# A change to a kernel

A Trainium2 kernel in raw Bass. Each change is traced through the code before it is run; then its result is given, and at the end why.

## The inputs

From the reference program:

~~~python
kernel_name = 'mk_adaln_ffn_d2_seqx_r8_55b6e7'
~~~

The reference program's inputs, by name, type and shape:

~~~text
x: float32 [128, 32, 512]
itok_B_2_6: int32 [128]
itok_B_4_50: int32 [128]
L0_cond_W_gate: float32 [1376, 512]
L0_cond_W_up: float32 [1376, 512]
L0_cond_W_down: float32 [512, 1376]
L0_cond_A_gate: float32 [1, 16, 16, 512]
L0_cond_B_gate: float32 [1, 16, 1376, 16]
L0_cond_A_up: float32 [1, 16, 16, 512]
L0_cond_B_up: float32 [1, 16, 1376, 16]
L0_cond_A_down: float32 [1, 16, 16, 1376]
L0_cond_B_down: float32 [1, 16, 512, 16]
L0_ffn_weight: float32 [512, 512]
L0_ffn_bias: float32 [512]
L1_cond_A: float32 [64, 512, 16]
L1_cond_B: float32 [64, 16, 512]
L1_ffn_lora_A: float32 [8, 16, 512]
L1_ffn_lora_B: float32 [8, 512, 16]
L1_ffn_W: float32 [512, 512]
L1_ffn_bias: float32 [512]
L1_ffn_lora_weights: float32 [8]
~~~

## The kernel

This version passes the check below. Parts that the changes do not touch are left out, as marked.

~~~python
from contextlib import ExitStack
import numpy as np
import concourse.bass as bass
from concourse import mybir
BATCH, SEQ, H = 128, 32, 512
F = 1376
RANK = 16
R0, R1 = 16, 64
N_LORA = 8
P = 128
TOKENS = BATCH * SEQ
G = TOKENS // P
GB = P // SEQ
KC = H // P
CHUNKS = [(1024, 352), (0, 512), (512, 512)]
BLOCKS = [(f, min(P, F - f)) for f in range(0, F, P)]
NBLK = len(BLOCKS)
CHUNK_BLOCKS = [range(8, 11), range(0, 4), range(4, 8)]
NC = len(CHUNKS)
T_AT = CHUNKS[0][1]
RING_LAG = [0, -1, 1]
QUAD = P // 4
ACT_SLOT = [0, 1, 0]
ACTT_SLOT = [0, 4, 0]
B_HALF = [0, 0, 1]
AW = KC * 2 * RANK
ADW = NBLK * RANK
GR = GB * RANK
GW = F + 2 * GR
GU_BANK = [(0, 1), (2, 0), (1, 2)]
MW = H + GR
MH = MW // 2
# ... lines 33 to 35 left out
ROWS_RING = 3
# ... lines 37 to 39 left out
ALU = mybir.AluOpType
ACT = mybir.ActivationFunctionType
def constants():
    p = np.arange(P)
    ident = np.eye(P, dtype=np.float32)
    own = (p[:, None] // SEQ == np.arange(GR)[None, :] // RANK) * np.float32(LORA0_SCALE)
    own_tok = np.concatenate([own, own], axis=1).astype(np.float32)
    own_row = (p[:, None] % GR // RANK == p[None, :] // SEQ).astype(np.float32)
    idx = np.zeros((P, GB + 2), np.float32)
    for b in range(GB):
        idx[:, b] = RANK * ((p % GR) // RANK == b)
    idx[:, GB] = p % RANK
    idx[:, GB + 1] = p
    return np.concatenate([ident, own_tok, own_row, idx], axis=1).astype(np.float32)
CONST_W = 3 * P + GB + 2
def build_adaln_ffn(nc, xT, x, wgu, signT, wd, bd, btab, atab, la, lbT, lw, w1T, a1, b1tab,
                    bias0, bias1, id0, id1, consts, sb_table, c_table, out):
    ctx = ExitStack()
    with ctx:
        base = (nc.sbuf_base + 31) // 32 * 32
        cursor = [base]
        def place(name, shape, dtype, at=None):
            n = 4 * int(np.prod(shape[1:]))
            n = (n + 31) // 32 * 32
            if at is None:
                at = cursor
            t = nc.alloc_sbuf_tensor_at(name, shape, dtype, offset=at[0])
            at[0] += n
            return t
        wg_at = cursor[0]
        wg_sb = place("wg_sb", [P, 2, KC, GW], f32r)
        wu_at = cursor[0]
        wu_sb = place("wu_sb", [P, 2, KC, F], f32r)
# ... lines 73 to 76 left out
        xT_sb = place("xT_sb", [P, KC, 2, P], f32r)
# ... lines 78 to 84 left out
        x_sb = place("x_sb", [P, H], f32)
        x1T_sb = place("x1T_sb", [P, KC, 2, P], f32r)
        act_sb = place("act_sb", [P, 2, 512], f32)
        actT_raw = place("actT_raw", [P, 4, P], f32)
        actT_sb = place("actT_sb", [P, 8, 2, P], f32r)
        td_own = place("td_own", [P, 2, GR], f32)
        tdT_sb = place("tdT_sb", [P, 2, P], f32r)
        t1_part = place("t1_part", [GR, P], f32)
        t1_sum = place("t1_sum", [P, P], f32)
        t1_sb = place("t1_sb", [P, 2, P], f32r)
        row_raw = place("row_raw", [P, H], f32)
        sbd_raw, c_raw = row_raw[0:GR, :], row_raw[GR:P, :]
        sbd_sb = place("sbd_sb", [P, H], f32r)
        c_sb = place("c_sb", [P, H], f32r)
        b1_raw = place("b1_raw", [P, GB, KC * RANK], f32)
        b1_sb = place("b1_sb", [P, KC, 2, GB, RANK], f32r)
        loop_end = cursor[0]
        bias_sb = place("bias_sb", [P, 2, H], f32)
# ... lines 103 to 110 left out
        ident = const_sb[:, 0:P]
# ... lines 112 to 116 left out
        def in_place(name, shape, at):
            whole = nc.alloc_sbuf_tensor_at(name + "_raw", shape, f32, offset=at[0])
            return whole, place(name + "_lo", shape, f32r, at)
# ... lines 120 to 141 left out
        assert loop_at[0] <= loop_end, (loop_at[0], loop_end)
        wd_hi = nc.alloc_sbuf_tensor_at("wd_hi", [P, KC, F], f32r, offset=wu_at)
        def bank(name):
            return ctx.enter_context(nc.psum_tensor(name, [P, 512], f32))
        gu_ps = [bank("gu0_ps"), bank("gu1_ps"), bank("gu2_ps")]
        y_ps = [bank("y0_ps"), bank("y1_ps")]
        actT_ps, x1T_ps, mix_ps = bank("actT_ps"), bank("x1T_ps"), bank("mix_ps")
        t1_ps, tdT_ps, tT_ps = mix_ps[:, 0:2 * P], mix_ps[:, 0:P], mix_ps[:, 2 * P:4 * P]
        out_ps = x1T_ps
        ring_ps = [y_ps[0], y_ps[1], actT_ps, x1T_ps]
        def sem(name):
            return ctx.enter_context(nc.semaphore(name))
        names = ("const_in", "bias_in", "id_in", "sign_in", "bd_in", "la_in", "lb_in", "w1_in",
                 "sign_done", "wd_hi", "wd_lo", "bd_hi", "bd_lo", "la_hi", "la_lo", "lb_scaled", "lb_hi", "lb_lo",
                 "ids_done", "dve_step", "down_mm", "down_hi", "down_lo", "sbd_mm", "sbd_out", "weff_mm", "weff_sum",
                 "weff_hi", "weff_lo", "a1_hi", "a1_lo", "c_mm", "c_out", "w_hi", "w_lo", "silu_ready")
        S = {n: sem("pro_" + n) for n in names}
        a1_in = [sem(f"pro_a1_in{k}") for k in range(2)]
        wd_in = [sem(f"pro_wd_in{k}") for k in range(KC)]
        wg_in = [sem(f"pro_wg_in{k}") for k in range(KC)]
        wu_in = [sem(f"pro_wu_in{k}") for k in range(KC)]
        rows_free = [sem(f"pro_rows_free{k}") for k in range(ROWS_RING)]
        names = ("xT_in", "xT_hi", "xT_lo", "x_in", "x_biased", "gate_mm", "up_mm", "silu_done", "act_done",
                 "act_tr", "turned", "actT_hi", "actT_lo", "down_mm", "a_in", "a_hi", "a_lo", "ad_hi", "ad_lo", "t_mm",
                 "t_masked", "t_tr", "tT_hi", "tT_lo", "td_masked", "td_tr", "tdT_hi", "tdT_lo", "y_mm", "x1_done",
                 "x1_tr", "x1T_hi", "x1T_lo", "x1_biased", "b1_in", "b1_hi", "b1_lo", "t1_mm", "t1_added", "t1_masked",
                 "t1_hi", "t1_lo", "c_in", "c_hi", "c_lo", "out_mm", "out_done", "stored", "b_in0", "b_in1", "b_hi", "b_lo",
                 "sbd_in", "sbd_hi", "sbd_lo", "idx")
        L = {n: sem(n) for n in names}
        block = ctx.enter_context(nc.Block())
        def after(engine, semaphore, count):
            if not isinstance(count, int) or count > 0:
                engine.wait_ge(semaphore, count)
        def hi(t):
            return t.bitcast(f32)
        def b_rows(c):
            return slice(B_HALF[c] * GR, (B_HALF[c] + 1) * GR)
        def b_rows_lo(c):
            return slice((1 - B_HALF[c]) * GR, (2 - B_HALF[c]) * GR)
        def rows_stored(engine):
            for k in range(ROWS_RING):
                engine.wait_ge(rows_free[k], 16 * len(range(k, 10, ROWS_RING)))
        @block.sync
        def _(sp):
            sp.dma_start(la_raw[:], la).then_inc(S["la_in"], 16)
# ... lines 187 to 193 left out
            def load_a(g):
                after(sp, L["ad_lo"], g)
                for b in range(GB):
                    at = nc.values_load(idx_feat[0:1, 0, bass.ds(g * GB + b, 1)], engines=[mybir.EngineType.SP],
                                        min_val=0, max_val=(R0 - 1) * P,
                                        skip_runtime_bounds_check_because="the ids are clamped on the chip")
                    sp.dma_start(a_raw[:, b, :], atab[bass.ds(at, P), :]).then_inc(L["a_in"], 16)
            def load_b1(g):
                after(sp, L["b1_lo"], g)
                for b in range(GB):
                    at = nc.values_load(idx_feat[0:1, 1, bass.ds(g * GB + b, 1)], engines=[mybir.EngineType.SP],
                                        min_val=0, max_val=(R1 - 1) * P,
                                        skip_runtime_bounds_check_because="the ids are clamped on the chip")
                    sp.dma_start(b1_raw[:, b, :], b1tab[bass.ds(at, P), :]).then_inc(L["b1_in"], 16)
# ... lines 208 to 227 left out
            def load_xT(g):
                after(sp, L["xT_lo"], g)
                sp.dma_start(xT_raw[:], xT[bass.ds(g * P, P), :].rearrange("p (k t) -> p k t", k=KC)
                             ).then_inc(L["xT_in"], 16)
            def load_x(g):
                after(sp, L["stored"], 16 * g)
                sp.dma_start(x_sb[:], x[bass.ds(g * P, P), :]).then_inc(L["x_in"], 16)
            def store(g):
                sp.wait_ge(L["out_done"], g + 1)
                sp.dma_start(out[bass.ds(g * P, P), :], x_sb[:]).then_inc(L["stored"], 16)
# ... lines 238 to 255 left out
        def _(pool):
# ... lines 257 to 261 left out
            def gather(dst, index, table, signal):
                nc.gpsimd.indirect_dma_start(
                    out=dst, out_offset=None, in_=table,
                    in_offset=bass.IndirectOffsetOnAxis(ap=index, axis=0)).then_inc(signal, 16)
            def rows_of_step(g, prev, nxt):
                n = 0
                for to, ids, at in ((row_sb, 0, g), (row_c, 1, prev), (row_b, 0, nxt)):
                    if at is not None:
                        nc.gpsimd.tensor_copy(to, idx_rows[:, ids, bass.ds(at, 1)]).then_inc(L["idx"], 1)
                        n += 1
                pool.wait_ge(L["idx"], n)
                pool.sem_clear(L["idx"])
            def index(to, row):
                nc.gpsimd.tensor_tensor(to, row, zero, ALU.add).then_inc(L["idx"], 1)
                pool.wait_ge(L["idx"], 1)
                pool.sem_clear(L["idx"])
            def gather_sbd(g):
                after(pool, L["sbd_lo"], g)
                index(now_sb, row_sb)
                gather(sbd_raw, now_sb[0:GR, :], sb_table, L["sbd_in"])
            def gather_c(g):
                after(pool, L["c_lo"], g)
                index(now_c, row_c)
                gather(c_raw, now_c[0:GR, :], c_table, L["c_in"])
            def gather_b(g, c):
                after(pool, L["b_lo"], (g - 1) * NC + 2 if c == 0 else g * NC + (1 if c == 1 else 0))
                index(now_b[c], row_b)
                gather(b_raw[b_rows(c), 0:2 * CHUNKS[c][1]], now_b[c][0:GR, :], btab[c], L[("b_in0", "b_in1")[B_HALF[c]]])
            def add_bias0(g):
                pool.wait_ge(L["x_in"], 16 * g + 16)
                nc.gpsimd.tensor_tensor(x_sb[:], x_sb[:], bias_sb[:, 0, :], ALU.add).then_inc(L["x_biased"], 1)
            def add_bias1(g):
                pool.wait_ge(L["x1_tr"], g + 1)
                nc.gpsimd.tensor_tensor(x_sb[:], x_sb[:], bias_sb[:, 1, :], ALU.add).then_inc(L["x1_biased"], 1)
            def split_xT(g):
                pool.wait_ge(L["xT_hi"], g + 1)
                nc.gpsimd.tensor_tensor(xT_sb[:, :, 1, :], xT_raw[:], hi(xT_sb[:, :, 0, :]), ALU.subtract
                                        ).then_inc(L["xT_lo"], 1)
            def step(g, prev, nxt):
                rows_of_step(g, prev, nxt)
                if prev is not None:
                    gather_c(prev)
                if nxt is not None:
                    gather_b(nxt, 0)
                if prev is not None:
                    add_bias0(prev)
                if nxt is not None:
                    gather_b(nxt, 2)
                if g is not None:
                    gather_sbd(g)
                if nxt is not None:
                    gather_b(nxt, 1)
                if prev is not None:
                    add_bias1(prev)
                if nxt is not None:
                    split_xT(nxt)
            pool.dma_start(bias_sb[:, 0, :], bias0.to_broadcast([P, H])).then_inc(S["bias_in"], 16)
            pool.dma_start(bias_sb[:, 1, :], bias1.to_broadcast([P, H])).then_inc(S["bias_in"], 16)
            rows_of_step(None, None, 0)
            pool.wait_ge(S["sbd_mm"], 2)
            gather_b(0, 0)
            gather_b(0, 2)
            split_xT(0)
            gather_b(0, 1)
            pool.wait_ge(S["down_mm"], NBLK)
            rows_stored(pool)
            pool.wait_ge(S["bias_in"], 32)
            step(0, None, 1)
            with pool.Fori(1, G - 1) as g:
                step(g, g - 1, g + 1)
            step(G - 1, G - 2, None)
            step(None, G - 1, None)
        @block.scalar
        def _(act):
            def copy(o, i):
                return nc.scalar.copy(o, i)
            def split_xT(g):
                act.wait_ge(L["xT_in"], 16 * g + 16)
                after(act, L["up_mm"], g * NC)
                copy(xT_sb[:, :, 0, :], xT_raw[:]).then_inc(L["xT_hi"], 1)
            def split_a(g):
                act.wait_ge(L["a_in"], 16 * GB * g + 16 * GB)
                after(act, L["t_mm"], g)
                copy(wg_a[:, 0], a_raw[:, :, 0:AW].rearrange("p b (k r) -> p b k r", k=KC)).then_inc(L["a_hi"], 1)
            def split_ad(g):
                act.wait_ge(L["a_in"], 16 * GB * g + 16 * GB)
                after(act, L["down_mm"], g * NC)
                copy(down_a[:, 0], a_raw[:, :, AW:].rearrange("p b (n r) -> p b n r", n=NBLK)).then_inc(L["ad_hi"], 1)
            def split_b(g, c):
                if c == 2:
                    act.wait_ge(L["b_in1"], 16 * g + 16)
                else:
                    act.wait_ge(L["b_in0"], 32 * g + 16 * (c + 1))
                after(act, L["up_mm"], (g - 1) * NC + c + 1)
                copy(b_sb[c][b_rows(c), :], b_raw[b_rows(c), 0:2 * CHUNKS[c][1]]).then_inc(L["b_hi"], 1)
            def split_sbd(g):
                act.wait_ge(L["sbd_in"], 16 * g + 16)
                after(act, L["y_mm"], g)
                copy(sbd_sb[0:GR, :], sbd_raw).then_inc(L["sbd_hi"], 1)
            def split_b1(g):
                act.wait_ge(L["b1_in"], 16 * GB * g + 16 * GB)
                after(act, L["t1_mm"], g)
                copy(b1_sb[:, :, 0, :, :].rearrange("p k b r -> p b k r"),
                     b1_raw[:].rearrange("p b (k r) -> p b k r", k=KC)).then_inc(L["b1_hi"], 1)
            def split_c(g):
                act.wait_ge(L["c_in"], 16 * g + 16)
                after(act, L["out_mm"], g)
                copy(c_sb[GR:P, :], c_raw).then_inc(L["c_hi"], 1)
            def silu(g, c):
                w = CHUNKS[c][1]
                act.wait_ge(L["gate_mm"], g * NC + c + 1)
                if c == 2:
                    act.wait_ge(L["act_tr"], g + 1)
                else:
                    after(act, L["turned"], 2 * g - c)
                nc.scalar.activation(act_sb[:, ACT_SLOT[c], 0:w], gu_ps[GU_BANK[c][0]][:, 0:w], ACT.Silu
                                     ).then_inc(L["silu_done"], 1)
            def split_actT(g, c):
                n = len(CHUNK_BLOCKS[c])
                if c == 0:
                    act.wait_ge(L["act_tr"], g + 1)
                else:
                    act.wait_ge(L["turned"], 2 * g + c)
                after(act, L["down_mm"], g * NC + RING_LAG[c])
                turned = actT_ps[:, 0:n * P].rearrange("p (n t) -> p n t", n=n) if c == 0 else actT_raw[:]
                copy(actT_sb[:, ACTT_SLOT[c]:ACTT_SLOT[c] + n, 0, :], turned).then_inc(L["actT_hi"], 1)
            def split_t(g):
                act.wait_ge(L["t_tr"], g + 1)
                after(act, L["up_mm"], g * NC)
                copy(tT_sb[:, 0, :, :], tT_ps.rearrange("p (u t) -> p u t", u=2)).then_inc(L["tT_hi"], 1)
            def split_td(g):
                act.wait_ge(L["td_tr"], g + 1)
                after(act, L["y_mm"], g)
                copy(tdT_sb[:, 0, :], tdT_ps).then_inc(L["tdT_hi"], 1)
            def split_x1(g):
                act.wait_ge(L["x1_tr"], g + 1)
                after(act, L["t1_mm"], g)
                copy(x1T_sb[:, :, 0, :], x1T_ps[:].rearrange("p (k t) -> p k t", k=KC)).then_inc(L["x1T_hi"], 1)
            def split_up(c):
                f, w = CHUNKS[c]
                for k in range(KC):
                    act.wait_ge(wu_in[k], 16)
                    copy(wu_sb[:, 0, k, f:f + w], wu_raw[:, k, f:f + w]).then_inc(S["w_hi"], 1)
            def split_t1(g):
                act.wait_ge(L["t1_masked"], g + 1)
                after(act, L["out_mm"], g)
                copy(t1_sb[:, 0, :], t1_sum[:]).then_inc(L["t1_hi"], 1)
            def step(g, prev, nxt):
                if g is not None:
                    split_b(g, 1)
                    split_b(g, 2)
                if prev is not None:
                    split_b1(prev)
                    split_sbd(prev)
                if g is not None:
                    split_t(g)
                if prev is not None:
                    split_actT(prev, 2)
                if g is not None:
                    silu(g, 0)
                if prev is not None:
                    split_c(prev)
                if g is not None:
                    silu(g, 1)
                    split_actT(g, 0)
                if prev is not None:
                    split_td(prev)
                if g is not None:
                    split_ad(g)
                if nxt is not None:
                    split_b(nxt, 0)
                if g is not None:
                    silu(g, 2)
                if prev is not None:
                    split_x1(prev)
                if nxt is not None:
                    split_a(nxt)
                if g is not None:
                    split_actT(g, 1)
                if nxt is not None:
                    split_xT(nxt)
                if prev is not None:
                    split_t1(prev)
            act.wait_ge(S["la_in"], 16)
            copy(la_hi[:], la_raw[:]).then_inc(S["la_hi"], 1)
            act.wait_ge(S["lb_scaled"], 1)
            copy(lb_hi[:], lb_raw[:]).then_inc(S["lb_hi"], 1)
            def split_a1(n):
                act.wait_ge(a1_in[n // 4], 16)
                after(act, S["c_mm"], n - A1_RING + 1)
                copy(a1_hi[:, n % A1_RING, :, :], a1_raw[:, n, :, :]).then_inc(S["a1_hi"], 1)
            def split_wd(k):
                act.wait_ge(wd_in[k], 16)
                copy(wd_hi[:, k, :], wd_raw[:, k, :]).then_inc(S["wd_hi"], 1)
            def rows_slot(n):
                after(act, rows_free[n % ROWS_RING], 16 * (n // ROWS_RING))
                return rows_out[:, n % ROWS_RING, :]
            for k in range(KC):
                act.wait_ge(S["weff_sum"], k + 1)
                copy(weff_hi[:, k, :], weff_raw[:, k, :]).then_inc(S["weff_hi"], 1)
                if k == 2:
                    split_a1(0)
# ... lines 464 to 481 left out
            for n, (_, m) in enumerate(BLOCKS):
                act.wait_ge(S["down_mm"], n + 1)
                copy(down_sb[0:m, n, 0, 0:H], ring_ps[(KC + 10 + n) % 4][0:m, :]).then_inc(S["down_hi"], 1)
                if n < KC:
                    act.wait_ge(wg_in[n], 16)
                    copy(wg_sb[:, 0, n, 0:F], wg_raw[:, n, 0:F]).then_inc(S["w_hi"], 1)
                if n == 4:
                    split_xT(0)
# ... lines 490 to 492 left out
                if n == 7:
                    act.wait_ge(S["const_in"], 16)
                    nc.scalar.activation(mix_ps[:, 0:1], ident[:, 0:1], ACT.Silu).then_inc(S["silu_ready"], 1)
            split_up(0)
            rows_stored(act)
            split_up(1)
            split_up(2)
            step(0, None, 1)
            with act.Fori(1, G - 1) as g:
                step(g, g - 1, g + 1)
            step(G - 1, G - 2, None)
            step(None, G - 1, None)
        @block.vector
        def _(dve):
            def lo(o, whole, high):
                return nc.vector.tensor_tensor(o, whole, hi(high), ALU.subtract)
            steps = [0]
            def link(instruction):
                steps[0] += 1
                instruction.then_inc(S["dve_step"], 1)
                dve.wait_ge(S["dve_step"], steps[0])
            def split_a(g):
                dve.wait_ge(L["a_hi"], g + 1)
                lo(wg_a[:, 1], a_raw[:, :, 0:AW].rearrange("p b (k r) -> p b k r", k=KC), wg_a[:, 0]
                   ).then_inc(L["a_lo"], 1)
            def split_ad(g):
                dve.wait_ge(L["ad_hi"], g + 1)
                lo(down_a[:, 1], a_raw[:, :, AW:].rearrange("p b (n r) -> p b n r", n=NBLK), down_a[:, 0]
                   ).then_inc(L["ad_lo"], 1)
            def split_b(g, c):
                dve.wait_ge(L["b_hi"], g * NC + c + 1)
                lo(b_sb[c][b_rows_lo(c), :], b_raw[b_rows(c), 0:2 * CHUNKS[c][1]], b_sb[c][b_rows(c), :]
                   ).then_inc(L["b_lo"], 1)
            def split_sbd(g):
                dve.wait_ge(L["sbd_hi"], g + 1)
                lo(sbd_sb[GR:, :], sbd_raw, sbd_sb[0:GR, :]).then_inc(L["sbd_lo"], 1)
            def split_b1(g):
                dve.wait_ge(L["b1_hi"], g + 1)
                lo(b1_sb[:, :, 1, :, :].rearrange("p k b r -> p b k r"),
                   b1_raw[:].rearrange("p b (k r) -> p b k r", k=KC),
                   b1_sb[:, :, 0, :, :].rearrange("p k b r -> p b k r")).then_inc(L["b1_lo"], 1)
            def split_c(g):
                dve.wait_ge(L["c_hi"], g + 1)
                lo(c_sb[0:GR, :], c_raw, c_sb[GR:P, :]).then_inc(L["c_lo"], 1)
            def gated(g, c):
                w = CHUNKS[c][1]
                dve.wait_ge(L["up_mm"], g * NC + c + 1)
                dve.wait_ge(L["silu_done"], g * NC + c + 1)
                a = act_sb[:, ACT_SLOT[c], 0:w]
                nc.vector.tensor_tensor(a, a, gu_ps[GU_BANK[c][1]][:, 0:w], ALU.mult).then_inc(L["act_done"], 1)
            def turn(g, c, quads, last):
                if 0 in quads:
                    dve.wait_ge(L["act_done"], g * NC + c + 1)
                a = act_sb[:, ACT_SLOT[c], :].rearrange("p (n f) -> p n f", n=4)
                for q in quads:
                    for r in range(4):
                        op = nc.vector.transpose(actT_raw[r * QUAD:(r + 1) * QUAD, :, q * QUAD:(q + 1) * QUAD],
                                                 a[q * QUAD:(q + 1) * QUAD, :, r * QUAD:(r + 1) * QUAD])
                if last:
                    op.then_inc(L["turned"], 1)
            def split_actT(g, c):
                n, at = len(CHUNK_BLOCKS[c]), ACTT_SLOT[c]
                dve.wait_ge(L["actT_hi"], g * NC + c + 1)
                turned = actT_ps[:, 0:n * P].rearrange("p (n t) -> p n t", n=n) if c == 0 else actT_raw[:]
                lo(actT_sb[:, at:at + n, 1, :], turned, actT_sb[:, at:at + n, 0, :]).then_inc(L["actT_lo"], 1)
            def own_t(g):
                dve.wait_ge(L["t_mm"], g + 1)
                after(dve, L["t_tr"], g)
                t = gu_ps[0][:, T_AT:T_AT + 2 * GR].rearrange("p (b u r) -> p u b r", b=GB, u=2)
                for d in range(2):
                    last = nc.vector.tensor_tensor(t_own[:, :, d, :].rearrange("p u (b r) -> p u b r", b=GB), t,
                                                   own_tok.rearrange("p (u b r) -> p u b r", u=2, b=GB), ALU.mult)
                last.then_inc(L["t_masked"], 1)
            def split_t(g):
                dve.wait_ge(L["tT_hi"], g + 1)
                lo(tT_sb[:, 1, :, :], tT_ps.rearrange("p (u t) -> p u t", u=2), tT_sb[:, 0, :, :]
                   ).then_inc(L["tT_lo"], 1)
            def own_td(g):
                dve.wait_ge(L["down_mm"], g * NC + NC)
                after(dve, L["td_tr"], g)
                for d in range(2):
                    last = nc.vector.tensor_tensor(td_own[:, d, :], y_ps[1][:, H - MH:MH], own_tok[:, 0:GR], ALU.mult)
                last.then_inc(L["td_masked"], 1)
            def split_td(g):
                dve.wait_ge(L["tdT_hi"], g + 1)
                lo(tdT_sb[:, 1, :], tdT_ps, tdT_sb[:, 0, :]).then_inc(L["tdT_lo"], 1)
            def add_y(g):
                dve.wait_ge(L["y_mm"], g + 1)
                dve.wait_ge(L["x_biased"], g + 1)
                nc.vector.tensor_tensor(x_sb[:, 0:MH], x_sb[:, 0:MH], y_ps[0][:, 0:MH], ALU.add)
                nc.vector.tensor_tensor(x_sb[:, MH:H], x_sb[:, MH:H], y_ps[1][:, 0:H - MH],
                                        ALU.add).then_inc(L["x1_done"], 1)
            def split_x1(g):
                dve.wait_ge(L["x1T_hi"], g + 1)
                lo(x1T_sb[:, :, 1, :], x1T_ps[:].rearrange("p (k t) -> p k t", k=KC), x1T_sb[:, :, 0, :]
                   ).then_inc(L["x1T_lo"], 1)
            def split_up(c):
                f, w = CHUNKS[c]
                for k in range(KC):
                    dve.wait_ge(S["w_hi"], KC + c * KC + k + 1)
                    lo(wu_sb[:, 1, k, f:f + w], wu_raw[:, k, f:f + w], wu_sb[:, 0, k, f:f + w]
                       ).then_inc(S["w_lo"], 1)
            def own_t1(g):
                dve.wait_ge(L["t1_mm"], g + 1)
                nc.vector.tensor_copy(t1_part[:], t1_ps[0:GR, 0:P]).then_inc(L["t1_added"], 1)
                dve.wait_ge(L["t1_added"], 3 * g + 1)
                nc.vector.tensor_tensor(t1_part[:], t1_part[:], t1_ps[0:GR, P:2 * P], ALU.add).then_inc(L["t1_added"], 1)
                dve.wait_ge(L["t1_added"], 3 * g + 2)
                nc.vector.tensor_tensor(t1_part[:], t1_part[:], t1_ps[GR:P, 0:P], ALU.add).then_inc(L["t1_added"], 1)
                dve.wait_ge(L["t1_added"], 3 * g + 3)
                for d in range(2):
                    last = nc.vector.tensor_tensor(t1_sum[d * GR:(d + 1) * GR, :], t1_part[:], own_row[0:GR, :], ALU.mult)
                last.then_inc(L["t1_masked"], 1)
            def split_t1(g):
                dve.wait_ge(L["t1_hi"], g + 1)
                lo(t1_sb[:, 1, :], t1_sum[:], t1_sb[:, 0, :]).then_inc(L["t1_lo"], 1)
            def add_out(g):
                dve.wait_ge(L["out_mm"], g + 1)
                dve.wait_ge(L["x1_biased"], g + 1)
                nc.vector.tensor_tensor(x_sb[:], x_sb[:], out_ps[:], ALU.add).then_inc(L["out_done"], 1)
            def step(g, prev, nxt):
                if prev is not None:
                    turn(prev, 2, (2,), False)
                if g is not None:
                    own_t(g)
                if prev is not None:
                    turn(prev, 2, (3,), True)
                if g is not None:
                    split_b(g, 1)
                    split_t(g)
                if prev is not None:
                    split_actT(prev, 2)
                    split_b1(prev)
                if g is not None:
                    gated(g, 0)
                    split_b(g, 2)
                if prev is not None:
                    split_sbd(prev)
                    own_td(prev)
                if g is not None:
                    split_actT(g, 0)
                if prev is not None:
                    split_td(prev)
                if g is not None:
                    split_ad(g)
                if nxt is not None:
                    split_b(nxt, 0)
                if g is not None:
                    gated(g, 1)
                if prev is not None:
                    add_y(prev)
                if g is not None:
                    turn(g, 1, range(4), True)
                if prev is not None:
                    split_x1(prev)
                if g is not None:
                    split_actT(g, 1)
                if nxt is not None:
                    split_a(nxt)
                if prev is not None:
                    split_c(prev)
                if g is not None:
                    gated(g, 2)
                if prev is not None:
                    own_t1(prev)
                    split_t1(prev)
                if g is not None:
                    turn(g, 2, (0, 1), False)
                if prev is not None:
                    add_out(prev)
            dve.wait_ge(S["lb_in"], 32)
            link(nc.vector.tensor_scalar(lw_sb[:, 1:2], lw_sb[:, 0:1], LORA1_SCALE, None, ALU.mult))
            nc.vector.tensor_scalar(lb_raw[:], lb_raw[:], lw_sb[:, 1:2], None, ALU.mult).then_inc(S["lb_scaled"], 1)
            dve.wait_ge(S["la_hi"], 1)
            lo(la_lo[:], la_raw[:], la_hi[:]).then_inc(S["la_lo"], 1)
            dve.wait_ge(S["lb_hi"], 1)
            lo(lb_lo[:], lb_raw[:], lb_hi[:]).then_inc(S["lb_lo"], 1)
            def split_a1(n):
                dve.wait_ge(S["a1_hi"], n + 1)
                lo(a1_lo[:, n, :, :], a1_raw[:, n, :, :], a1_hi[:, n % A1_RING, :, :]).then_inc(S["a1_lo"], 1)
            dve.wait_ge(S["w1_in"], 16)
            for k in range(KC + 1):
# ... lines 675 to 678 left out
                if k > 0:
                    dve.wait_ge(S["weff_hi"], k)
                    lo(weff_lo[:, k - 1, :], weff_raw[:, k - 1, :], weff_hi[:, k - 1, :]).then_inc(S["weff_lo"], 1)
                if k == KC - 1:
                    split_a1(0)
# ... lines 684 to 705 left out
            for k in range(KC):
                dve.wait_ge(S["wd_hi"], k + 1)
                lo(wd_lo[:, k, :], wd_raw[:, k, :], wd_hi[:, k, :]).then_inc(S["wd_lo"], 1)
            for n, (_, m) in enumerate(BLOCKS):
                dve.wait_ge(S["down_hi"], n + 1)
                lo(down_sb[0:m, n, 1, 0:H], ring_ps[(KC + 10 + n) % 4][0:m, :], down_sb[0:m, n, 0, 0:H]
                   ).then_inc(S["down_lo"], 1)
                if n < KC:
                    dve.wait_ge(S["w_hi"], n + 1)
                    lo(wg_sb[:, 1, n, 0:F], wg_raw[:, n, 0:F], wg_sb[:, 0, n, 0:F]).then_inc(S["w_lo"], 1)
                if n == 4:
                    split_a(0)
                if n == 5:
                    split_b(0, 0)
            split_up(0)
            split_up(1)
            split_up(2)
            step(0, None, 1)
            with dve.Fori(1, G - 1) as g:
                step(g, g - 1, g + 1)
            step(G - 1, G - 2, None)
            step(None, G - 1, None)
        @block.tensor
        def _(pe):
            def product(o, terms, signal, start=True, stop=True, check=True):
                for n, (w, m) in enumerate(terms):
                    last = nc.tensor.matmul(o, w, m, start=start and n == 0, stop=stop and n == len(terms) - 1,
                                            skip_group_check=not check)
                return last.then_inc(signal, 1) if signal is not None else last
            THREE = ((0, 0), (0, 1), (1, 0))
            def first(g):
                return isinstance(g, int) and g == 0
            def gate(g, c):
# ... lines 739 to 745 left out
                    w += 2 * GR
                elif c == 1:
                    after(pe, L["act_done"], g * NC)
                else:
                    pe.wait_ge(L["act_done"], g * NC + 1)
                last = product(gu_ps[GU_BANK[c][0]][:, 0:w], [(xT_sb[:, k, a, :], wg_sb[:, b, k, f:f + w])
                                                             for k in range(KC) for a, b in THREE], None)
                if c == 0:
                    last.then_inc(L["t_mm"], 1)
            def up(g, c):
                f, w = CHUNKS[c]
                if first(g):
                    pe.wait_ge(S["w_lo"], KC + (c + 1) * KC)
                after(pe, L["silu_done"], g * NC + c)
                product(gu_ps[GU_BANK[c][1]][:, 0:w], [(xT_sb[:, k, a, :], wu_sb[:, b, k, f:f + w])
                                                       for k in range(KC) for a, b in THREE], None)
            def lora(g, c, u):
                w = CHUNKS[c][1]
                if c == 0 and u == 0:
                    pe.wait_ge(L["tT_lo"], g + 1)
                if u == 0:
                    pe.wait_ge(L["b_lo"], g * NC + c + 1)
                product(gu_ps[GU_BANK[c][u]][:, 0:w], [(tT_sb[:, a, u, :], b_sb[c][:, u * w:(u + 1) * w])
                                                       for a in range(2)],
                        L[("gate_mm", "up_mm")[u]], start=False, check=False)
            def t_transpose(g):
                if first(g):
                    pe.wait_ge(S["silu_ready"], 1)
                pe.wait_ge(L["t_masked"], g + 1)
                after(pe, L["tT_lo"], g)
                for u in range(2):
                    last = nc.tensor.transpose(tT_ps[:, u * P:(u + 1) * P],
                                               t_own[:, u, :, :].rearrange("p d r -> p (d r)"), ident)
                last.then_inc(L["t_tr"], 1)
            def act_transpose(g, c):
                pe.wait_ge(L["act_done"], g * NC + c + 1)
                after(pe, L["actT_lo"], (g - 1) * NC + c + 1)
                if first(g):
                    pe.wait_ge(S["down_lo"], NBLK)
                for n, blk in enumerate(CHUNK_BLOCKS[c]):
                    m = BLOCKS[blk][1]
                    last = nc.tensor.transpose(actT_ps[0:m, n * P:(n + 1) * P],
                                               act_sb[:, ACT_SLOT[c], n * P:n * P + m], ident)
                last.then_inc(L["act_tr"], 1)
            def down(g, c):
                pe.wait_ge(L["actT_lo"], g * NC + c + 1)
                if c == 0:
                    pe.wait_ge(L["ad_lo"], g + 1)
                    after(pe, L["x1_done"], g)
                for n, blk in enumerate(CHUNK_BLOCKS[c]):
                    m = BLOCKS[blk][1]
                    for a, b in THREE:
                        for half in range(2):
                            last = nc.tensor.matmul(
                                y_ps[half][:, 0:MH], actT_sb[0:m, ACTT_SLOT[c] + n, a, :],
                                down_sb[0:m, blk, b, half * MH:(half + 1) * MH],
                                start=c == 0 and n == 0 and (a, b) == (0, 0),
                                stop=c == NC - 1 and n == len(CHUNK_BLOCKS[c]) - 1 and (a, b) == (1, 0))
                last.then_inc(L["down_mm"], 1)
            def td_transpose(g):
                pe.wait_ge(L["td_masked"], g + 1)
                after(pe, L["t1_added"], 3 * g)
                nc.tensor.transpose(tdT_ps, td_own[:].rearrange("p d r -> p (d r)"), ident).then_inc(L["td_tr"], 1)
            def down_lora(g):
                pe.wait_ge(L["tdT_lo"], g + 1)
                pe.wait_ge(L["sbd_lo"], g + 1)
                for a in range(2):
                    for half, (c0, c1) in enumerate(((0, MH), (MH, H))):
                        last = nc.tensor.matmul(y_ps[half][:, 0:c1 - c0], tdT_sb[:, a, :], sbd_sb[:, c0:c1],
                                                start=False, stop=a == 1, skip_group_check=True)
                last.then_inc(L["y_mm"], 1)
            def x1_transpose(g):
                pe.wait_ge(L["x1_done"], g + 1)
                after(pe, L["out_done"], g)
                for k in range(KC):
                    last = nc.tensor.transpose(x1T_ps[:, k * P:(k + 1) * P], x_sb[:, k * P:(k + 1) * P], ident)
                last.then_inc(L["x1_tr"], 1)
            def t1_product(g):
                pe.wait_ge(L["x1T_lo"], g + 1)
                pe.wait_ge(L["b1_lo"], g + 1)
                after(pe, L["t1_added"], 3 * g)
                product(t1_ps, [(b1_sb[:, k, :, :, :].rearrange("p h b r -> p (h b r)"),
                                 x1T_sb[:, k, :, :].rearrange("p h t -> p (h t)"))
                                for k in range(KC)], L["t1_mm"])
            def out_product(g):
                pe.wait_ge(L["t1_lo"], g + 1)
                pe.wait_ge(L["c_lo"], g + 1)
                product(out_ps[:], [(t1_sb[:, a, :], c_sb[:]) for a in range(2)], L["out_mm"])
            def step(g, prev, nxt):
                if g is not None:
                    gate(g, 0)
                    up(g, 0)
                    t_transpose(g)
                    gate(g, 1)
                    lora(g, 0, 0)
                    lora(g, 0, 1)
                if prev is not None:
                    down(prev, 2)
                if g is not None:
                    lora(g, 1, 0)
                    act_transpose(g, 0)
                if prev is not None:
                    td_transpose(prev)
                if g is not None:
                    up(g, 1)
                    lora(g, 1, 1)
                if prev is not None:
                    down_lora(prev)
                if g is not None:
                    gate(g, 2)
                    lora(g, 2, 0)
                if prev is not None:
                    x1_transpose(prev)
                if g is not None:
                    down(g, 0)
                    up(g, 2)
                    lora(g, 2, 1)
                if prev is not None:
                    t1_product(prev)
                if g is not None:
                    down(g, 1)
                if prev is not None:
                    out_product(prev)
            pe.wait_ge(S["la_lo"], 1)
            pe.wait_ge(S["lb_lo"], 1)
            la_parts, lb_parts = (la_hi, la_lo), (lb_hi, lb_lo)
            for k in range(KC):
                product(ring_ps[k][:], [(la_parts[a][:, k * P:(k + 1) * P], lb_parts[b][:]) for a, b in THREE],
                        S["weff_mm"])
            weff = (weff_hi, weff_lo)
            for n in range(8):
                pe.wait_ge(S["a1_lo"], n + 1)
                after(pe, S["c_out"], n - 3)
# ... lines 879 to 895 left out
                else:
                    pe.wait_ge(S["down_lo"], n - 3)
                product(ring_ps[(KC + 10 + n) % 4][0:m, :], [(half[:, k, f:f + m], sign_sb[:, k, :])
                                                             for k in range(KC) for half in (wd_hi, wd_lo)],
                        S["down_mm"])
            step(0, None, 1)
            with pe.Fori(1, G - 1) as g:
                step(g, g - 1, g + 1)
            step(G - 1, G - 2, None)
            step(None, G - 1, None)
def kernel(**inputs):
    import concourse.bacc as bacc
    from concourse.bass_utils import run_bass_kernel_spmd
    v = {n: np.ascontiguousarray(a) for n, a in inputs.items()}
    x = v["x"].reshape(TOKENS, H)
    feat = lambda a: a.reshape(KC, P, -1).transpose(1, 0, 2)
    gate_b = v["L0_cond_B_gate"][0].transpose(0, 2, 1).reshape(R0 * RANK, F)
    up_b = v["L0_cond_B_up"][0].transpose(0, 2, 1).reshape(R0 * RANK, F)
    a_rows = np.concatenate([v["L0_cond_A_gate"][0][:, None], v["L0_cond_A_up"][0][:, None]], axis=1)
    a_rows = a_rows.reshape(R0, 2, RANK, KC, P).transpose(0, 4, 3, 1, 2).reshape(R0 * P, AW)
    ad_rows = np.zeros((R0, RANK, NBLK * P), np.float32)
    ad_rows[:, :, 0:F] = v["L0_cond_A_down"][0]
    ad_rows = ad_rows.reshape(R0, RANK, NBLK, P).transpose(0, 3, 2, 1).reshape(R0 * P, ADW)
    arrays = {
        "xT": x.reshape(G, P, KC, P).transpose(0, 3, 2, 1).reshape(G * P, H),
        "x": x,
        "wgu": np.stack([feat(v["L0_cond_W_gate"].T), feat(v["L0_cond_W_up"].T)], axis=1).reshape(P, 2 * KC, F),
        "signT": feat(v["L0_ffn_weight"].T),
        "wd": feat(v["L0_cond_W_down"]),
        "bd": feat(v["L0_cond_B_down"][0].transpose(1, 0, 2).reshape(H, R0 * RANK)),
        **{f"btab{c}": np.concatenate([gate_b[:, f:f + w], up_b[:, f:f + w]], axis=1)
           for c, (f, w) in enumerate(CHUNKS)},
        "atab": np.concatenate([a_rows, ad_rows], axis=1),
        "la": v["L1_ffn_lora_A"].reshape(N_LORA * RANK, H),
        "lbT": v["L1_ffn_lora_B"].transpose(0, 2, 1).reshape(N_LORA * RANK, H),
        "lw": np.repeat(v["L1_ffn_lora_weights"], RANK).reshape(P, 1),
        "w1T": feat(v["L1_ffn_W"].T),
        "a1": v["L1_cond_A"].reshape(8, 8, KC, P, RANK).transpose(3, 0, 2, 1, 4).reshape(P, 8, KC, P),
        "b1tab": v["L1_cond_B"].reshape(R1, RANK, KC, P).transpose(0, 3, 2, 1).reshape(R1 * P, KC * RANK),
        "bias0": v["L0_ffn_bias"].reshape(1, H),
        "bias1": v["L1_ffn_bias"].reshape(1, H),
        "id0": v["itok_B_2_6"].reshape(1, BATCH),
        "id1": v["itok_B_4_50"].reshape(1, BATCH),
        "consts": constants(),
    }
    arrays = {n: np.ascontiguousarray(a) for n, a in arrays.items()}
    nc = bacc.Bacc("TRN2", target_bir_lowering=False, num_devices=1)
    args = {n: nc.dram_tensor(f"in_{n}", a.shape, mybir.dt.from_np(a.dtype), kind="ExternalInput").ap()
            for n, a in arrays.items()}
    args["btab"] = [args.pop(f"btab{c}") for c in range(NC)]
    args["sb_table"] = nc.dram_tensor("sb_table", (R0 * RANK, H), f32, kind="Internal").ap()
    args["c_table"] = nc.dram_tensor("c_table", (R1 * RANK, H), f32, kind="Internal").ap()
    args["out"] = nc.dram_tensor("out_x", (TOKENS, H), f32, kind="ExternalOutput").ap()
    build_adaln_ffn(nc, **args)
    r = run_bass_kernel_spmd(nc, [{f"in_{n}": a for n, a in arrays.items()}], core_ids=[0])
    return r.results[0]["out_x"].reshape(BATCH, SEQ, H)
~~~

## The check

Each version is built for the chip and then run in the instruction-level simulator with its race detector on. The run must end, and the outputs must be finite and agree with the reference within bounds. A version can fail by a data race, a semaphore race, a deadlock, NaN or inf, wrong values, a read of memory that it has not written, or a refusal by the build. The simulator fills memory that was never written with NaN and refuses most reads of bytes that still belong to an earlier tile.

## Change 1, to the kernel above

~~~diff
--- before.py
+++ after.py
@@ -148,6 +148,7 @@
         actT_ps, x1T_ps, mix_ps = bank("actT_ps"), bank("x1T_ps"), bank("mix_ps")
         t1_ps, tdT_ps, tT_ps = mix_ps[:, 0:2 * P], mix_ps[:, 0:P], mix_ps[:, 2 * P:4 * P]
         out_ps = x1T_ps
+        end_ps = [x1T_ps, actT_ps]
         ring_ps = [y_ps[0], y_ps[1], actT_ps, x1T_ps]
         def sem(name):
             return ctx.enter_context(nc.semaphore(name))
@@ -168,12 +169,18 @@
                  "t1_hi", "t1_lo", "c_in", "c_hi", "c_lo", "out_mm", "out_done", "stored", "b_in0", "b_in1", "b_hi", "b_lo",
                  "sbd_in", "sbd_hi", "sbd_lo", "idx")
         L = {n: sem(n) for n in names}
+        names = ("y_mm", "x1_done", "x1_tr", "x1T_hi", "x1T_lo")
+        E = {n: sem("end_" + n) for n in names}
         block = ctx.enter_context(nc.Block())
         def after(engine, semaphore, count):
             if not isinstance(count, int) or count > 0:
                 engine.wait_ge(semaphore, count)
         def hi(t):
             return t.bitcast(f32)
+        def last(g):
+            return isinstance(g, int) and g == G - 1
+        def in_psum(g, c):
+            return c == 0 or (c == 2 and last(g))
         def b_rows(c):
             return slice(B_HALF[c] * GR, (B_HALF[c] + 1) * GR)
         def b_rows_lo(c):
@@ -330,7 +337,11 @@
             with pool.Fori(1, G - 1) as g:
                 step(g, g - 1, g + 1)
             step(G - 1, G - 2, None)
-            step(None, G - 1, None)
+            rows_of_step(None, G - 1, None)
+            gather_c(G - 1)
+            add_bias0(G - 1)
+            pool.wait_ge(E["x1_tr"], 2)
+            nc.gpsimd.tensor_tensor(x_sb[:], x_sb[:], bias_sb[:, 1, :], ALU.add).then_inc(L["x1_biased"], 1)
         @block.scalar
         def _(act):
             def copy(o, i):
@@ -378,12 +389,12 @@
                                      ).then_inc(L["silu_done"], 1)
             def split_actT(g, c):
                 n = len(CHUNK_BLOCKS[c])
-                if c == 0:
-                    act.wait_ge(L["act_tr"], g + 1)
+                if in_psum(g, c):
+                    act.wait_ge(L["act_tr"], g + 1 + c // 2)
                 else:
                     act.wait_ge(L["turned"], 2 * g + c)
                 after(act, L["down_mm"], g * NC + RING_LAG[c])
-                turned = actT_ps[:, 0:n * P].rearrange("p (n t) -> p n t", n=n) if c == 0 else actT_raw[:]
+                turned = actT_ps[:, 0:n * P].rearrange("p (n t) -> p n t", n=n) if in_psum(g, c) else actT_raw[:]
                 copy(actT_sb[:, ACTT_SLOT[c]:ACTT_SLOT[c] + n, 0, :], turned).then_inc(L["actT_hi"], 1)
             def split_t(g):
                 act.wait_ge(L["t_tr"], g + 1)
@@ -442,6 +453,17 @@
                     split_xT(nxt)
                 if prev is not None:
                     split_t1(prev)
+            def finish(g):
+                split_actT(g, 2)
+                split_b1(g)
+                split_sbd(g)
+                split_c(g)
+                split_td(g)
+                for k in range(2):
+                    act.wait_ge(E["x1_tr"], k + 1)
+                    copy(x1T_sb[:, 2 * k:2 * k + 2, 0, :], end_ps[k][:, 0:2 * P].rearrange("p (k t) -> p k t", k=2)
+                         ).then_inc(E["x1T_hi"], 1)
+                split_t1(g)
             act.wait_ge(S["la_in"], 16)
             copy(la_hi[:], la_raw[:]).then_inc(S["la_hi"], 1)
             act.wait_ge(S["lb_scaled"], 1)
@@ -501,7 +523,7 @@
             with act.Fori(1, G - 1) as g:
                 step(g, g - 1, g + 1)
             step(G - 1, G - 2, None)
-            step(None, G - 1, None)
+            finish(G - 1)
         @block.vector
         def _(dve):
             def lo(o, whole, high):
@@ -553,7 +575,7 @@
             def split_actT(g, c):
                 n, at = len(CHUNK_BLOCKS[c]), ACTT_SLOT[c]
                 dve.wait_ge(L["actT_hi"], g * NC + c + 1)
-                turned = actT_ps[:, 0:n * P].rearrange("p (n t) -> p n t", n=n) if c == 0 else actT_raw[:]
+                turned = actT_ps[:, 0:n * P].rearrange("p (n t) -> p n t", n=n) if in_psum(g, c) else actT_raw[:]
                 lo(actT_sb[:, at:at + n, 1, :], turned, actT_sb[:, at:at + n, 0, :]).then_inc(L["actT_lo"], 1)
             def own_t(g):
                 dve.wait_ge(L["t_mm"], g + 1)
@@ -656,10 +678,29 @@
                 if prev is not None:
                     own_t1(prev)
                     split_t1(prev)
-                if g is not None:
+                if nxt is not None:
                     turn(g, 2, (0, 1), False)
                 if prev is not None:
                     add_out(prev)
+            def finish(g):
+                split_actT(g, 2)
+                split_b1(g)
+                split_sbd(g)
+                split_c(g)
+                own_td(g)
+                split_td(g)
+                dve.wait_ge(L["x_biased"], g + 1)
+                for k, (c0, c1) in enumerate(((0, MH), (MH, H))):
+                    dve.wait_ge(E["y_mm"], k + 1)
+                    nc.vector.tensor_tensor(x_sb[:, c0:c1], x_sb[:, c0:c1], y_ps[k][:, 0:c1 - c0], ALU.add
+                                            ).then_inc(E["x1_done"], 1)
+                for k in range(2):
+                    dve.wait_ge(E["x1T_hi"], k + 1)
+                    lo(x1T_sb[:, 2 * k:2 * k + 2, 1, :], end_ps[k][:, 0:2 * P].rearrange("p (k t) -> p k t", k=2),
+                       x1T_sb[:, 2 * k:2 * k + 2, 0, :]).then_inc(E["x1T_lo"], 1)
+                own_t1(g)
+                split_t1(g)
+                add_out(g)
             dve.wait_ge(S["lb_in"], 32)
             link(nc.vector.tensor_scalar(lw_sb[:, 1:2], lw_sb[:, 0:1], LORA1_SCALE, None, ALU.mult))
             nc.vector.tensor_scalar(lb_raw[:], lb_raw[:], lw_sb[:, 1:2], None, ALU.mult).then_inc(S["lb_scaled"], 1)
@@ -724,7 +765,7 @@
             with dve.Fori(1, G - 1) as g:
                 step(g, g - 1, g + 1)
             step(G - 1, G - 2, None)
-            step(None, G - 1, None)
+            finish(G - 1)
         @block.tensor
         def _(pe):
             def product(o, terms, signal, start=True, stop=True, check=True):
@@ -752,13 +793,16 @@
                                                              for k in range(KC) for a, b in THREE], None)
                 if c == 0:
                     last.then_inc(L["t_mm"], 1)
-            def up(g, c):
+            def up(g, c, turning=None):
                 f, w = CHUNKS[c]
                 if first(g):
                     pe.wait_ge(S["w_lo"], KC + (c + 1) * KC)
                 after(pe, L["silu_done"], g * NC + c)
-                product(gu_ps[GU_BANK[c][1]][:, 0:w], [(xT_sb[:, k, a, :], wu_sb[:, b, k, f:f + w])
-                                                       for k in range(KC) for a, b in THREE], None)
+                for k in range(KC):
+                    product(gu_ps[GU_BANK[c][1]][:, 0:w], [(xT_sb[:, k, a, :], wu_sb[:, b, k, f:f + w])
+                                                           for a, b in THREE], None, start=k == 0, stop=k == KC - 1)
+                    if k == 0 and turning is not None:
+                        td_transpose(turning)
             def lora(g, c, u):
                 w = CHUNKS[c][1]
                 if c == 0 and u == 0:
@@ -779,7 +823,7 @@
                 last.then_inc(L["t_tr"], 1)
             def act_transpose(g, c):
                 pe.wait_ge(L["act_done"], g * NC + c + 1)
-                after(pe, L["actT_lo"], (g - 1) * NC + c + 1)
+                after(pe, L["actT_lo"], g * NC + 1 if c == 2 else (g - 1) * NC + c + 1)
                 if first(g):
                     pe.wait_ge(S["down_lo"], NBLK)
                 for n, blk in enumerate(CHUNK_BLOCKS[c]):
@@ -844,10 +888,7 @@
                 if g is not None:
                     lora(g, 1, 0)
                     act_transpose(g, 0)
-                if prev is not None:
-                    td_transpose(prev)
-                if g is not None:
-                    up(g, 1)
+                    up(g, 1, turning=prev)
                     lora(g, 1, 1)
                 if prev is not None:
                     down_lora(prev)
@@ -856,16 +897,59 @@
                     lora(g, 2, 0)
                 if prev is not None:
                     x1_transpose(prev)
-                if g is not None:
+                if nxt is not None:
                     down(g, 0)
-                    up(g, 2)
-                    lora(g, 2, 1)
+                up(g, 2)
+                lora(g, 2, 1)
                 if prev is not None:
                     t1_product(prev)
-                if g is not None:
-                    down(g, 1)
+                down(g, 0 if nxt is None else 1)
                 if prev is not None:
                     out_product(prev)
+            def keep_busy(n):
+                for _ in range(n):
+                    nc.tensor.matmul(gu_ps[0][:], wg_sb[:, 0, 0, 0:P], wg_sb[:, 0, 0, 0:512], start=True, stop=True)
+            def finish(g):
+                act_transpose(g, 2)
+                down(g, 1)
+                down(g, 2)
+                td_transpose(g)
+                keep_busy(1)
+                pe.wait_ge(L["sbd_lo"], g + 1)
+                halves = ((0, MH), (MH, H))
+                pe.wait_ge(L["tdT_hi"], g + 1)
+                for k, (c0, c1) in enumerate(halves):
+                    nc.tensor.matmul(y_ps[k][:, 0:c1 - c0], tdT_sb[:, 0, :], sbd_sb[:, c0:c1], start=False, stop=False,
+                                     skip_group_check=True)
+                pe.wait_ge(L["tdT_lo"], g + 1)
+                for k, (c0, c1) in enumerate(halves):
+                    nc.tensor.matmul(y_ps[k][:, 0:c1 - c0], tdT_sb[:, 1, :], sbd_sb[:, c0:c1], start=False, stop=True,
+                                     skip_group_check=True).then_inc(E["y_mm"], 1)
+                keep_busy(1)
+                pe.wait_ge(L["out_done"], g)
+                for k in range(KC):
+                    if k % 2 == 0:
+                        pe.wait_ge(E["x1_done"], k // 2 + 1)
+                    turned = nc.tensor.transpose(end_ps[k // 2][:, k % 2 * P:(k % 2 + 1) * P], x_sb[:, k * P:(k + 1) * P],
+                                                 ident)
+                    if k % 2 == 1:
+                        turned.then_inc(E["x1_tr"], 1)
+                keep_busy(2)
+                pe.wait_ge(L["b1_lo"], g + 1)
+                pe.wait_ge(L["t1_added"], 3 * g)
+                for k in range(KC):
+                    if k % 2 == 0:
+                        pe.wait_ge(E["x1T_lo"], k // 2 + 1)
+                    last_one = nc.tensor.matmul(t1_ps, b1_sb[:, k, :, :, :].rearrange("p h b r -> p (h b r)"),
+                                                x1T_sb[:, k, :, :].rearrange("p h t -> p (h t)"),
+                                                start=k == 0, stop=k == KC - 1)
+                last_one.then_inc(L["t1_mm"], 1)
+                keep_busy(8)
+                pe.wait_ge(L["c_lo"], g + 1)
+                pe.wait_ge(L["t1_hi"], g + 1)
+                nc.tensor.matmul(out_ps[:], t1_sb[:, 0, :], c_sb[:], start=True, stop=False)
+                pe.wait_ge(L["t1_lo"], g + 1)
+                nc.tensor.matmul(out_ps[:], t1_sb[:, 1, :], c_sb[:], start=False, stop=True).then_inc(L["out_mm"], 1)
             pe.wait_ge(S["la_lo"], 1)
             pe.wait_ge(S["lb_lo"], 1)
             la_parts, lb_parts = (la_hi, la_lo), (lb_hi, lb_lo)
@@ -902,7 +986,7 @@
             with pe.Fori(1, G - 1) as g:
                 step(g, g - 1, g + 1)
             step(G - 1, G - 2, None)
-            step(None, G - 1, None)
+            finish(G - 1)
 def kernel(**inputs):
     import concourse.bacc as bacc
     from concourse.bass_utils import run_bass_kernel_spmd
~~~

### Trace

1. The hunks, in order.
   - `end_ps = [x1T_ps, actT_ps]` aliases two PSUM banks.
   - Five new semaphores `E[...]`, plus the helpers `last(g)` and `in_psum(g, c)`.
   - The Pool tail becomes gather_c, add_bias0, a wait on `E["x1_tr"]` 2, then bias1.
   - `split_actT` on ACT and DVE reads `actT_ps` for group 31, chunk 2.
   - ACT gets `finish`. DVE gets `finish`, and `turn(g, 2, (0, 1))` runs only with `nxt`.
   - PE `up` is split per k with `td_transpose` after k = 0, and `act_transpose` gets a new count for c == 2.
   - PE `step` reorders `down` when `nxt is None`. `keep_busy` and PE `finish` are new.
   Constants: G = 32, NC = 3, GR = 64, MH = 288.

2. Helper names. Many inner functions assign `last`, but those are locals. `in_psum` closes over the outer `last`. For a loop register, `isinstance(g, int)` is false. Values 0 and 30 are not G - 1, so only g = 31 with c = 2 takes the new path.

3. Loop body: `up(g, 1, turning=prev)`. The order of terms is unchanged (k outer, THREE inner). `start` is true only at k = 0 and its first term, and `stop` only at k = 3 and its last. The transpose writes `mix_ps`, while the open group is in `gu_ps[0]` (`GU_BANK[1][1]` = 0). `first_mm` clears only the output's own bank, as the Trainium skill's PSUM page states, so the open group keeps its bits.
   Three matmuls now run before the `td_masked` wait. Could they overwrite a live read of `gu_ps[0]`? `silu(g,0)` is closed by `silu_done` g*3+1, and `own_t(g)` by `t_masked` in `t_transpose`. `gated(g,0)` reads bank 1. Nothing else in bank 0 depended on the moved wait.
   Could the swap deadlock? `own_td(prev)` on DVE needs `down_mm` of prev's chunk 2, issued earlier on PE, and `gated(g,0)`, whose up_mm is also earlier. Neither needs `up(g,1)`.

4. PE step 31 (`nxt` None): lora(2,0), x1_transpose(30), up(31,2), lora(2,1), t1_product(30), down(31,0), out_product(30). up(31,2) writes bank 2 after `silu_done` 95, which covers silu(31,1)'s read. down(31,0) waits actT_lo 94, ad_lo 32 and x1_done 31; step 31 of DVE and ACT supplies all three before needing any later PE signal.
   DVE's `gated(31,2)` needs up_mm 96, issued before t1_product(30). ACT's `split_actT(31,1)` needs turned 63 and down_mm 92; both are met. Middle trips with `nxt` keep the old order.

5. Chunk 2 of group 31.
   - PE `act_transpose(31,2)` waits act_done 96 and actT_lo 94. Count 94 is split_actT(31,0), the last reader of `actT_ps`.
   - act_tr goes from 32 to 33, and ACT waits 31+1+1 = 33.
   - ACT also waits down_mm 94, so down(31,0) has finished with slots 0..2. Slot 3's reader down(30,2) is earlier.
   - actT_hi and actT_lo reach 96, as down(31,2) expects. The four blocks are 128 wide, so `actT_ps` 0:512 is fully written.
   The dropped turn would have made `turned` 64; the largest remaining wait is 63.

6. ACT and DVE `finish` order. Both do actT, b1, sbd, c, td. c before td needs `gather_c(31)`. Pool reaches it after add_bias1(30), which waits x1_tr 31, then waits c_lo 31 from DVE step 31. No signal from PE `finish` is required, so there is no cycle. split_c's out_mm 31 comes from out_product(30). split_sbd waits `L["y_mm"]` 31, from down_lora(30), so it is unaffected by the move to `E["y_mm"]`.

7. down_lora in `finish`. The first pair waits tdT_hi 32 and sbd_lo 32 and reads only `tdT_sb[:, 0, :]`, written by ACT. The second pair waits tdT_lo 32. DVE's `own_td` read of `y_ps[1]` 224:288 precedes td_masked, so it precedes the writes to that bank. DVE reads `y_ps[0]` at `E["y_mm"]` 1 while PE may still write `y_ps[1]`: separate banks.

8. x1 halves. DVE writes x_sb 0:288, then 288:512. The transposes of 0:256 wait `E["x1_done"]` 1. k = 2 covers 256:384, straddling 288, and waits 2. Reading 0:256 beside a write of 288:512 is disjoint.
   Are the banks free? `end_ps[0]` waits out_done 31, which add_out(30) supplies; `end_ps[1]` was drained at actT_lo 96. ACT on one bank and PE or DVE on the other never meet: DVE k waits x1T_hi k+1, and PE's next write to `x1T_ps` follows x1T_lo 2.
   ACT overwrites `x1T_sb` without naming t1_mm 31, but its earlier `split_b1(31)` waits `L["t1_mm"]` 31; this closes it.

9. `keep_busy` writes all of `gu_ps[0]`. Its last reader is `gated(31,1)`, act_done 95, and PE has waited 96. Its operands are f32r weights `wg_sb[:, 0, 0, 0:512]`, outside the adapter columns and already used by gate(g,1); N = 512 fits one bank. The prologue wait for those weights lies in the omitted part of `gate`, which this diff does not alter.

10. Tail. t1_product waits b1_lo 32 and t1_added 93. The mix bank's tdT readers ended at tdT_lo 32, and tT's readers at tT_lo 32. own_t1 takes t1_added to 96. The out matmuls wait t1_hi, then t1_lo, with start on the first and stop on the second. Pool adds bias1 after `E["x1_tr"]` 2, when every transpose has read x_sb; the DVE adds precede that through x1_done. x1_biased reaches 32, add_out(31) gives out_done 32, and the store proceeds. `L["x1_tr"]` 32 and `L["x1_done"]` 32 have no printed waiter. Some SP lines are omitted, but the printed SP helpers do not use those names.

11. Weighing. No operand is illegal: Pool touches only SBUF, and PSUM writes are fp32. Five more semaphores on roughly 110 stay below the 256 on the core, of which some are reserved. The riskiest new access is the reuse of `actT_ps` for both chunk 2 and the x1 transposes; `pe.wait_ge(L["actT_lo"], g * NC + c + 1)` in down(31,2) closes it. The forecast is a pass.

Verdict before the run: it passes the check (chance of passing: 90 in 100).

### Result

The version passed the check. It also gave the right result on a Trainium2 chip.

## Why change 1 passed

A near version failed with a data race:

~~~text
PsumBankConflict: PSUM bank conflict (core 0): Activation READ(x1T_ps) and the earlier PE WRITE(x1T_ps) both use PSUM bank 6, partitions 0-31, and nothing orders them: the earlier instruction is PE instruction #5652 and engine Activation is only synchronized with PE instructions through #5650.
Prior Instruction I-2354 :  PE Matmult out=[dt.float32@x1T_ps_set+384:[[512, 128], [1, 128]]] in=[dt.float32@const_sb_77_set:[[390, 128], [1, 128]], dt.float32@x_sb_61_set+384:[[512, 128], [1, 128]]] start_tensor_calc=True stop_tensor_calc=True is_transpose=True tile_size=(128, 128) tile_position=(0, 0)  update:S[end_x1_tr]++1
[cut]
~~~

From that version to this one:

~~~diff
--- before.py
+++ after.py
@@ -149,4 +149,5 @@
         t1_ps, tdT_ps, tT_ps = mix_ps[:, 0:2 * P], mix_ps[:, 0:P], mix_ps[:, 2 * P:4 * P]
         out_ps = x1T_ps
+        end_ps = [x1T_ps, actT_ps]
         ring_ps = [y_ps[0], y_ps[1], actT_ps, x1T_ps]
         def sem(name):
@@ -181,6 +182,4 @@
         def in_psum(g, c):
             return c == 0 or (c == 2 and last(g))
-        def half(k):
-            return slice(k * H // 2, (k + 1) * H // 2)
         def b_rows(c):
             return slice(B_HALF[c] * GR, (B_HALF[c] + 1) * GR)
@@ -463,5 +462,5 @@
                 for k in range(2):
                     act.wait_ge(E["x1_tr"], k + 1)
-                    copy(x1T_sb[:, 2 * k:2 * k + 2, 0, :], x1T_ps[:, half(k)].rearrange("p (k t) -> p k t", k=2)
+                    copy(x1T_sb[:, 2 * k:2 * k + 2, 0, :], end_ps[k][:, 0:2 * P].rearrange("p (k t) -> p k t", k=2)
                          ).then_inc(E["x1T_hi"], 1)
                 split_t1(g)
@@ -698,5 +697,5 @@
                 for k in range(2):
                     dve.wait_ge(E["x1T_hi"], k + 1)
-                    lo(x1T_sb[:, 2 * k:2 * k + 2, 1, :], x1T_ps[:, half(k)].rearrange("p (k t) -> p k t", k=2),
+                    lo(x1T_sb[:, 2 * k:2 * k + 2, 1, :], end_ps[k][:, 0:2 * P].rearrange("p (k t) -> p k t", k=2),
                        x1T_sb[:, 2 * k:2 * k + 2, 0, :]).then_inc(E["x1T_lo"], 1)
                 own_t1(g)
@@ -932,5 +931,6 @@
                     if k % 2 == 0:
                         pe.wait_ge(E["x1_done"], k // 2 + 1)
-                    turned = nc.tensor.transpose(x1T_ps[:, k * P:(k + 1) * P], x_sb[:, k * P:(k + 1) * P], ident)
+                    turned = nc.tensor.transpose(end_ps[k // 2][:, k % 2 * P:(k % 2 + 1) * P], x_sb[:, k * P:(k + 1) * P],
+                                                 ident)
                     if k % 2 == 1:
                         turned.then_inc(E["x1_tr"], 1)
~~~

The riskiest place is the split x1 hand-off in `finish`. PE signals `E["x1_tr"]` after transposes k = 0 and 1, then runs k = 2 and 3, while ACT starts its first copy at `act.wait_ge(E["x1_tr"], k + 1)` with k = 0. PE's second pair and ACT's first read therefore have no order between them.

In the near version both halves lay in `x1T_ps`, at different columns. The message names that pair and its one bank, bank 6: ACT READ of `x1T_ps` against the PE transpose at `x1T_ps_set+384`, which is k = 3, with ACT synchronized only through an earlier PE instruction. Disjoint columns do not help: the Trainium skill's PSUM page counts a conflict by bank and 32-partition quadrant.

Here `end_ps = [x1T_ps, actT_ps]` with `end_ps[k // 2]` puts k = 2 and 3 in another bank. That bank is free: its last readers are split_actT(31,2) on ACT and DVE, and `pe.wait_ge(L["actT_lo"], g * NC + c + 1)` in down(31,2) waits for 96. `x1T_ps` is free by `pe.wait_ge(L["out_done"], g)`. The later out product into `x1T_ps` follows `E["x1T_lo"]` 2, so both DVE reads are over.

The trace in hindsight. The forecast was right. Step 8 decided it: it found ACT's read of one bank beside PE's writes of the other, and closed the reuse of `actT_ps` with actT_lo 96. Step 11 names that bank reuse as the riskiest access; the near version's failure was the sharing of one bank by the two halves, which step 8 covers. Recounted: act_tr 33, actT_lo 94 then 96, t1_added 93 to 96, out_done 31 then 32 agree with the code. Step 9 leans on the omitted part of `gate` for the weights' prologue wait, and step 10 on omitted SP lines; the pass settles both for the simulator. The chip run gave the right result.

To carry over. When a PSUM hand-off is split so that a reader starts on the first part while PE still writes the second, check that the parts lie in different banks, and that each borrowed bank's last reader is waited for.
